# A change to a kernel

A Trainium2 kernel in Tile for eight cores. Each change is traced through the code before it is run; then its result is given, and at the end why.

## The inputs

From the reference program:

~~~python
kernel_name = 'mk_cond_seq_d1_seqx_r2_1c16f7'
~~~

The reference program's inputs, by name, type and shape, before any split over the cores:

~~~text
x: bfloat16 [16, 512, 512]
condB_gatescore: bfloat16 [16]
L0_cond_Wq: bfloat16 [512, 512]
L0_cond_bq: bfloat16 [512]
L0_cond_Wk: bfloat16 [512, 512]
L0_cond_bk: bfloat16 [512]
L0_cond_Wv: bfloat16 [512, 512]
L0_cond_bv: bfloat16 [512]
L0_cond_Wo: bfloat16 [512, 512]
L0_cond_bo: bfloat16 [512]
L0_cond_W1: bfloat16 [512, 2048]
L0_cond_b1: bfloat16 [2048]
L0_cond_W2: bfloat16 [2048, 512]
L0_cond_b2: bfloat16 [512]
L0_cond_gamma1: bfloat16 [512]
L0_cond_beta1: bfloat16 [512]
L0_cond_gamma2: bfloat16 [512]
L0_cond_beta2: bfloat16 [512]
~~~

## The kernel

This version passes the check below.

~~~python
from concourse import mybir
import concourse.bass as bass
import concourse.tile as tile
from concourse.masks import make_identity
from concourse.libnrt import PhysicalAddress, get_dma_mask_from_physical, logical_to_physical_core_id
BF = mybir.dt.bfloat16
F32 = mybir.dt.float32
I32 = mybir.dt.int32
ALU = mybir.AluOpType
ACT = mybir.ActivationFunctionType
AX = mybir.AxisListType
P = 128
T = 512
C = 512
H = 16
DH = 32
FF = 2048
NB = 2
NT = 4
KC = 4
KF = 16
EPS = 1e-5
SCALE = 1.0 / (32.0 ** 0.5)
BOUND = 75.0
OFF = (0, 512, 896, 1152)
WID = (512, 384, 256, 128)
def input_shard_spec():
    ax = ("core_a", "core_b", "hbm")
    return {"x": (ax, None, None), "condB_gatescore": (ax,)}
def kernel(tc, ins, outs):
    nc = tc.nc
    W = {k[len("L0_cond_"):]: v for k, v in ins.items() if k.startswith("L0_cond_")}
    x_in, g_in = ins["x"], ins["condB_gatescore"]
    out = outs[0]
    with (
        tc.sbuf_pool(name="const", bufs=1) as cp,
        tc.sbuf_pool(name="wts", bufs=1) as wp,
        tc.sbuf_pool(name="act", bufs=1) as ap_,
        tc.sbuf_pool(name="work", bufs=2) as wk,
        tc.sbuf_pool(name="small", bufs=4) as sm,
        tc.psum_pool(name="ps_s", bufs=2) as ps_s,
        tc.psum_pool(name="ps_c", bufs=1) as ps_c,
        tc.psum_pool(name="ps_m", bufs=3) as ps_m,
    ):
        at_cm = tc.sbuf_pool(name="attn", bufs=1)
        at = at_cm.__enter__()
        xs = [[ap_.tile([P, C], BF, name=f"x{b}{i}") for i in range(NT)] for b in range(NB)]
        for i in range(NT):
            nc.sync.dma_start(out=xs[0][i][:], in_=x_in[0, i * P:(i + 1) * P, :])
        def load_w(nme, kc, n, eng):
            t = (at if nme in ("Wq", "Wk", "Wv") else wp).tile([P, kc, n], BF, name=f"w_{nme}")
            eng.dma_start(out=t[:], in_=W[nme].rearrange("(k p) n -> p k n", p=P))
            return t
        Wq = load_w("Wq", KC, C, nc.sync)
        Wk = load_w("Wk", KC, C, nc.sync)
        Wv = load_w("Wv", KC, C, nc.sync)
        vec = cp.tile([40, P], BF, name="vec")
        rows = {}
        r0 = 0
        for nme, n in (("gamma1", 4), ("beta1", 4), ("bq", 4), ("bk", 4), ("gamma2", 4), ("beta2", 4), ("b1", 16)):
            nc.gpsimd.dma_start(out=vec[r0:r0 + n, :], in_=W[nme].rearrange("(r p) -> r p", p=P))
            rows[nme] = r0
            r0 += n
        gate = cp.tile([P, NB], BF, name="gate")
        nc.gpsimd.dma_start(out=gate[:], in_=g_in[:].partition_broadcast(P))
        bvb = cp.tile([P, C], BF, name="bvb")
        nc.gpsimd.dma_start(out=bvb[:], in_=W["bv"][:].partition_broadcast(P))
        bob = cp.tile([P, C], BF, name="bob")
        nc.gpsimd.dma_start(out=bob[:], in_=W["bo"][:].partition_broadcast(P))
        b2b = cp.tile([P, C], BF, name="b2b")
        nc.gpsimd.dma_start(out=b2b[:], in_=W["b2"][:].partition_broadcast(P))
        for i in range(NT):
            nc.sync.dma_start(out=xs[1][i][:], in_=x_in[1, i * P:(i + 1) * P, :])
        Wo = load_w("Wo", KC, C, nc.sync)
        W1 = load_w("W1", KC, FF, nc.sync)
        W2 = load_w("W2", KF, C, nc.sync)
        ident = cp.tile([P, P], BF, name="ident")
        make_identity(nc, ident[:])
        nhalf = cp.tile([P, 1], F32, name="nhalf")
        nc.gpsimd.memset(nhalf[:], -0.5)
        sel = cp.tile([P, 4], BF, name="sel")
        nc.gpsimd.memset(sel[:], 0.0)
        for hh in range(4):
            nc.gpsimd.memset(sel[32 * hh:32 * hh + 32, hh:hh + 1], 1.0)
        ones16 = cp.tile([H, P], BF, name="ones16")
        nc.gpsimd.memset(ones16[:], 1.0)
        colv = cp.tile([P, 40], F32, name="colv")
        pt = ps_m.tile([P, 512], BF, name="pm")
        nc.tensor.transpose(pt[:, 0:40], vec[:], ident[0:40, 0:40])
        nc.vector.tensor_copy(colv[:], pt[:, 0:40])
        def col(nme, k):
            return colv[:, rows[nme] + k:rows[nme] + k + 1]
        gf = cp.tile([P, NB], F32, name="gf")
        nc.gpsimd.tensor_copy(gf[:], gate[:])
        omg = cp.tile([P, NB], F32, name="omg")
        nc.gpsimd.tensor_scalar(omg[:], gf[:], -1.0, 1.0, ALU.mult, ALU.add)
        QT = [at.tile([P, KC, T], BF, name=f"QT{b}") for b in range(NB)]
        KT = [at.tile([P, KC, T], BF, name=f"KT{b}") for b in range(NB)]
        V = [at.tile([P, NT, H, DH + 1], BF, name=f"V{b}") for b in range(NB)]
        ctx = [at.tile([P, NT, H, DH], BF, name=f"ctx{b}") for b in range(NB)]
        for b in range(NB):
            nc.gpsimd.memset(V[b][:, :, :, DH:DH + 1], 1.0)
        def layernorm(src, dst):
            st = sm.tile([P, 6], F32, name="bn_st")
            nc.vector.bn_stats(st[:], src)
            mv = sm.tile([P, 2], F32, name="bn_mv")
            nc.vector.bn_aggr(mv[:], st[:])
            ve = sm.tile([P, 1], F32, name="bn_ve")
            nc.gpsimd.tensor_scalar(ve[:], mv[:, 1:2], EPS, None, ALU.add)
            rs = sm.tile([P, 1], F32, name="bn_rs")
            nc.gpsimd.tensor_tensor(rs[:], ve[:], nhalf[:], ALU.pow)
            nc.vector.tensor_scalar(dst, src, mv[:, 0:1], rs[:], ALU.subtract, ALU.mult)
        def transpose_chunks(srcs, gname, bname, dst):
            def mk(k):
                def f():
                    p = ps_m.tile([P, 512], BF, name="pm")
                    for i in range(NT):
                        nc.tensor.transpose(p[:, i * P:(i + 1) * P], srcs[i][:, k * P:(k + 1) * P], ident[:])
                    nc.vector.tensor_scalar(dst[:, k, :], p[:], col(gname, k), col(bname, k), ALU.mult, ALU.add)
                return f
            return [mk(k) for k in range(KC)]
        safe_scale = [None] * NB
        bad_i = [None] * NB
        def qkv_chunks(b):
            st = {}
            def ln():
                st["xn"] = []
                for i in range(NT):
                    t = wk.tile([P, C], BF, name="xn", bufs=5)
                    layernorm(xs[b][i][:], t[:])
                    st["xn"].append(t)
                st["hT"] = wk.tile([P, KC, T], BF, name="hT", bufs=3)
                st["tr"] = transpose_chunks(st["xn"], "gamma1", "beta1", st["hT"])
            chunks = [(lambda k=k: st["tr"][k]()) for k in range(KC)]
            pend = []
            def sel_mm():
                which, g, sq = pend.pop(0)
                nrm = st["nrm"]
                for i in range(NT):
                    nc.tensor.matmul(nrm[:, i, which, 4 * g:4 * g + 4], lhsT=sq[:, i * P:(i + 1) * P], rhs=sel[:],
                                     start=True, stop=True)
            def qk(which, g):
                if which == 0 and g == 0:
                    st["nrm"] = ps_m.tile([P, NT, 2, H], F32, name="pm")
                Wm, bn, dst = ((Wq, "bq", QT[b]), (Wk, "bk", KT[b]))[which]
                hT = st["hT"]
                p = ps_m.tile([P, 512], F32, name="pm")
                for k in range(KC):
                    nc.tensor.matmul(p[:], lhsT=Wm[:, k, g * P:(g + 1) * P], rhs=hT[:, k, :],
                                     start=(k == 0), stop=(k == KC - 1))
                if b == 0 and which == 1:
                    nc.scalar.activation(dst[:, g, :], p[:], ACT.Identity, bias=col(bn, g))
                else:
                    nc.vector.tensor_scalar(dst[:, g, :], p[:], col(bn, g), None, ALU.add)
                sq = at.tile([P, T], BF, name="sq", bufs=3)
                if b == 0:
                    nc.scalar.activation(sq[:], p[:], ACT.Square, bias=col(bn, g))
                else:
                    nc.gpsimd.tensor_tensor(sq[:], dst[:, g, :], dst[:, g, :], ALU.mult)
                if len(pend) == 2:
                    sel_mm()
                pend.append((which, g, sq))
            def v(i):
                if i == 1:
                    while pend:
                        sel_mm()
                    nmx = sm.tile([P, 2, H], BF, name="nmx")
                    nc.vector.tensor_reduce(nmx[:], st["nrm"][:].rearrange("p i w h -> p w h i"), AX.X, ALU.max)
                    st["nmx"] = nmx
                if i == 2:
                    pt = ps_m.tile([P, 2, P], BF, name="pm")
                    for w in range(2):
                        nc.tensor.transpose(pt[0:H, w, :], st["nmx"][:, w, :], ident[:])
                    nmax = sm.tile([H, 2], F32, name="nmax")
                    nc.vector.tensor_reduce(nmax[:], pt[0:H], AX.X, ALU.max)
                    prod = sm.tile([H, 1], F32, name="nprod")
                    nc.vector.tensor_tensor(prod[:], nmax[:, 0:1], nmax[:, 1:2], ALU.mult)
                    bad = sm.tile([H, 1], BF, name="nbad")
                    nc.vector.tensor_scalar(bad[:], prod[:], (BOUND / SCALE) ** 2, None, ALU.is_gt)
                    st["bad"] = bad
                if i == 3:
                    pc = ps_m.tile([P, 512], F32, name="pm")
                    nc.tensor.matmul(pc[:, 0:1], lhsT=ones16[:], rhs=st["bad"][:], start=True, stop=True)
                    ss = cp.tile([P, 1], F32, name=f"safe{b}")
                    nc.vector.tensor_scalar(ss[:], pc[:, 0:1], 0.5, SCALE, ALU.is_lt, ALU.mult)
                    safe_scale[b] = ss
                    bi = cp.tile([1, 1], I32, name=f"bad{b}")
                    nc.vector.tensor_scalar(bi[:], pc[0:1, 0:1], 0.5, None, ALU.is_gt)
                    bad_i[b] = bi
                hT = st["hT"]
                p = ps_m.tile([P, 512], F32, name="pm")
                for k in range(KC):
                    nc.tensor.matmul(p[:], lhsT=hT[:, k, i * P:(i + 1) * P], rhs=Wv[:, k, :],
                                     start=(k == 0), stop=(k == KC - 1))
                nc.vector.tensor_tensor(V[b][:, i, :, 0:DH], p[:].rearrange("p (h d) -> p h d", h=H),
                                        bvb[:].rearrange("p (h d) -> p h d", h=H), ALU.add)
            chunks += [(lambda w=w, g=g: qk(w, g)) for w in range(2) for g in range(4)]
            chunks += [(lambda i=i: v(i)) for i in range(NT)]
            return ln, chunks
        last_exp = [None]
        last_mask = {}
        def after(inst, prev, why):
            tc.add_manual_dep(inst.ins, prev.ins.name,
                              mybir.DependencyInfo(mybir.DependencyClass.NoSync, mybir.DependencyReason.SCHED_ONLY),
                              reason=why)
        def attn_visits(b):
            pts = {}
            def score(p_, unit):
                g, pr = divmod(p_, 2)
                if unit[0] == 0:
                    pts[p_] = at.tile([P, 2, 1280], BF, name="pT", bufs=3)
                pt_ = pts[p_]
                s = ps_s.tile([P, 2, 512], F32, name="s")
                o0 = OFF[unit[0]]
                w = sum(WID[j] for j in unit)
                for j in unit:
                    for hh in range(2):
                        q = 32 * (2 * pr + hh)
                        o = OFF[j] - o0
                        nc.tensor.matmul(s[:, hh, o:o + WID[j]],
                                         lhsT=KT[b][q:q + 32, g, j * P:(j + 1) * P],
                                         rhs=QT[b][q:q + 32, g, j * P:T],
                                         start=True, stop=True)
                e = nc.scalar.activation(pt_[:, :, o0:o0 + w], s[:, :, 0:w], ACT.Exp, scale=safe_scale[b][:])
                last_exp[0] = e
                for j in unit:
                    blk = pt_[:, :, OFF[j]:OFF[j] + P]
                    last_mask[b, g] = nc.gpsimd.affine_select(out=blk, in_=blk, compare_op=ALU.is_ge, fill=0.0, base=0,
                                                              pattern=[[0, 2], [1, P]], channel_multiplier=-1)
            def av(p_):
                g, pr = divmod(p_, 2)
                pt_ = pts.pop(p_)
                c = ps_c.tile([P, NT, 2, DH + 1], F32, name="c")
                h0 = 4 * g + 2 * pr
                for i in range(NT):
                    for hh in range(2):
                        for j in range(i + 1):
                            o = OFF[j] + (i - j) * P
                            nc.tensor.matmul(c[:, i, hh, :], lhsT=pt_[:, hh, o:o + P], rhs=V[b][:, j, h0 + hh, :],
                                             start=(j == 0), stop=(j == i))
                r = sm.tile([P, NT, 2, 1], F32, name="rl")
                nc.vector.reciprocal(r[:], c[:, :, :, DH:DH + 1])
                nc.vector.tensor_tensor(ctx[b][:, :, h0:h0 + 2, :], c[:, :, :, 0:DH],
                                        r[:].broadcast_to([P, NT, 2, DH]), ALU.mult)
            vis = []
            for p_ in range(8):
                def va(p_=p_):
                    score(p_, (0,))
                    score(p_, (1,))
                def vb(p_=p_):
                    score(p_, (2, 3))
                    if p_ > 0:
                        av(p_ - 1)
                vis += [va, vb]
            return vis, lambda: av(7)
        def exact_attn(b):
            rv = nc.values_load(bad_i[b][:], min_val=0, max_val=1)
            with tc.If(rv > 0):
                for h in range(H):
                    g, q = h // 4, 32 * (h % 4)
                    for i in range(NT):
                        kw = (i + 1) * P
                        s = ps_m.tile([P, 512], F32, name="pm")
                        nc.tensor.matmul(s[:, 0:kw], lhsT=QT[b][q:q + 32, g, i * P:(i + 1) * P],
                                         rhs=KT[b][q:q + 32, g, 0:kw], start=True, stop=True)
                        sb = wk.tile([P, 512], F32, name="ex_s", bufs=1)
                        nc.vector.tensor_scalar(sb[:, 0:kw], s[:, 0:kw], SCALE, None, ALU.mult)
                        nc.gpsimd.affine_select(out=sb[:, i * P:kw], in_=sb[:, i * P:kw], compare_op=ALU.is_ge,
                                                fill=-3.0e38, base=0, pattern=[[-1, P]], channel_multiplier=1)
                        m = sm.tile([P, 1], F32, name="ex_m")
                        nc.vector.tensor_reduce(m[:], sb[:, 0:kw], AX.X, ALU.max)
                        nc.vector.tensor_scalar(sb[:, 0:kw], sb[:, 0:kw], m[:], -1.0e4, ALU.subtract, ALU.max)
                        pe = wk.tile([P, 512], BF, name="ex_p", bufs=1)
                        nc.scalar.activation(pe[:, 0:kw], sb[:, 0:kw], ACT.Exp)
                        pt = ps_m.tile([P, 512], BF, name="pm")
                        for j in range(i + 1):
                            nc.tensor.transpose(pt[:, j * P:(j + 1) * P], pe[:, j * P:(j + 1) * P], ident[:])
                        pts = wk.tile([P, 512], BF, name="ex_t", bufs=1)
                        nc.vector.tensor_copy(pts[:, 0:kw], pt[:, 0:kw])
                        cc_ = ps_m.tile([P, 512], F32, name="pm")
                        for j in range(i + 1):
                            nc.tensor.matmul(cc_[:, 0:DH + 1], lhsT=pts[:, j * P:(j + 1) * P], rhs=V[b][:, j, h, :],
                                             start=(j == 0), stop=(j == i))
                        r = sm.tile([P, 1], F32, name="ex_r")
                        nc.vector.reciprocal(r[:], cc_[:, DH:DH + 1])
                        nc.vector.tensor_scalar(ctx[b][:, i, h, :], cc_[:, 0:DH], r[:], None, ALU.mult)
        rr = {}
        h2T = {}
        def oproj_chunks(b):
            st = {"xn": []}
            def init():
                st["cT"] = wk.tile([P, KC, T], BF, name="cT")
                gb = wk.tile([P, C], F32, name="gb", bufs=1)
                nc.gpsimd.tensor_tensor(gb[:], bob[:], b2b[:], ALU.add)
                nc.gpsimd.tensor_scalar(gb[:], gb[:], gf[:, b:b + 1], None, ALU.mult)
                for i in range(NT):
                    r_ = wk.tile([P, C], F32, name="rr", bufs=8)
                    nc.gpsimd.tensor_tensor(r_[:], xs[b][i][:], gb[:], ALU.add)
                    rr[b, i] = r_
            def tr(i):
                p = ps_m.tile([P, 512], BF, name="pm")
                src = ctx[b][:, i].rearrange("p h d -> p (h d)")
                for k in range(KC):
                    nc.tensor.transpose(p[:, k * P:(k + 1) * P], src[:, k * P:(k + 1) * P], ident[:])
                nc.vector.tensor_copy(st["cT"][:, :, i * P:(i + 1) * P], p[:].rearrange("p (k t) -> p k t", k=KC))
            def mm(i):
                xb = wk.tile([P, C], F32, name="xb", bufs=2)
                nc.gpsimd.tensor_tensor(xb[:], xs[b][i][:], bob[:], ALU.add)
                p = ps_m.tile([P, 512], F32, name="pm")
                for k in range(KC):
                    nc.tensor.matmul(p[:], lhsT=st["cT"][:, k, i * P:(i + 1) * P], rhs=Wo[:, k, :],
                                     start=(k == 0), stop=(k == KC - 1))
                t = wk.tile([P, C], F32, name="x1", bufs=3)
                nc.vector.tensor_tensor(t[:], p[:], xb[:], ALU.add)
                nc.vector.scalar_tensor_tensor(rr[b, i][:], p[:], gf[:, b:b + 1], rr[b, i][:], ALU.mult, ALU.add)
                n = wk.tile([P, C], BF, name="xn", bufs=5)
                layernorm(t[:], n[:])
                st["xn"].append(n)
                if i == NT - 1:
                    h2T[b] = wk.tile([P, KC, T], BF, name="hT", bufs=3)
                    st["tr"] = transpose_chunks(st["xn"], "gamma2", "beta2", h2T[b])
            trs = [(lambda i=i: tr(i)) for i in range(NT)]
            mms = [(lambda i=i: mm(i)) for i in range(NT)]
            t2 = [(lambda k=k: st["tr"][k]()) for k in range(KC)]
            return init, trs, mms, t2
        gT = {0: [], 1: []}
        pair = [None]
        def ff1_chunk(b, f, bulk):
            if f % 4 == 0:
                gT[b].append(wk.tile([P, 4, T], BF, name="gT", bufs=6))
            gt = gT[b][f // 4]
            if bulk:
                p = ps_m.tile([P, 512], F32, name="pm")[:]
            else:
                if f % 2 == 0:
                    pair[0] = ps_s.tile([P, 2, 512], F32, name="s")
                p = pair[0][:, f % 2, :]
            for k in range(KC):
                nc.tensor.matmul(p, lhsT=W1[:, k, f * P:(f + 1) * P], rhs=h2T[b][:, k, :],
                                 start=(k == 0), stop=(k == KC - 1))
            if bulk:
                nc.vector.tensor_scalar(gt[:, f % 4, :], p, col("b1", f), None, ALU.add)
                if f % 4 == 3:
                    return gt
            else:
                e = nc.scalar.activation(gt[:, f % 4, :], p, ACT.Gelu, bias=col("b1", f))
                after(e, last_exp[0], "act table order")
        osb = {}
        def ff2_chunk(b, i):
            o = ap_.tile([P, C], BF, name=f"o{b}{i}")
            p = ps_m.tile([P, 512], F32, name="pm")
            for f in range(KF):
                nc.tensor.matmul(p[:], lhsT=gT[b][f // 4][:, f % 4, i * P:(i + 1) * P], rhs=W2[:, f, :],
                                 start=(f == 0), stop=(f == KF - 1))
            nc.vector.scalar_tensor_tensor(o[:], p[:], gf[:, b:b + 1], rr[b, i][:], ALU.mult, ALU.add)
            osb[b, i] = o
        with tc.manual_schedule(engines={mybir.EngineType.PE}):
            ln0, a0 = qkv_chunks(0)
            ln1, a1 = qkv_chunks(1)
            ln0()
            for f in a0:
                f()
            ln1()
            s0, s0_end = attn_visits(0)
            for i, f in enumerate(s0):
                f()
                a1[i]()
            init0, tr0, mm0, t20 = oproj_chunks(0)
            init1, tr1, mm1, t21 = oproj_chunks(1)
            s1, s1_end = attn_visits(1)
            s1[0]()
            s0_end()
            s1[1]()
            exact_attn(0)
            init0()
            n = 2
            for f in tr0:
                f()
            for i in range(0, 4, 2):
                s1[n]()
                n += 1
                mm0[i]()
                mm0[i + 1]()
            for i in range(3):
                s1[n]()
                n += 1
            for f in t20[0:2]:
                f()
            s1[n]()
            n += 1
            for f in t20[2:4]:
                f()
            bulk = []
            f = 0
            while n < 16:
                s1[n]()
                n += 1
                g_ = ff1_chunk(0, f, True)
                if g_ is not None:
                    bulk.append(g_)
                f += 1
            NBULK = 12
            g_ = ff1_chunk(0, f, True)
            f += 1
            s1_end()
            while f < NBULK:
                g_ = ff1_chunk(0, f, True)
                if g_ is not None:
                    bulk.append(g_)
                f += 1
            for gt in bulk:
                e = nc.scalar.activation(gt[:], gt[:], ACT.Gelu)
                after(e, last_exp[0], "act table order")
            exact_attn(1)
            init1()
            for c_ in tr1:
                c_()
            for c_ in mm1:
                c_()
            while f < KF:
                ff1_chunk(0, f, False)
                f += 1
            ff2_chunk(0, 0)
            for c_ in t21:
                c_()
            for i in range(1, 4):
                ff2_chunk(0, i)
            for f in range(KF):
                ff1_chunk(1, f, False)
            for i in range(NT):
                ff2_chunk(1, i)
        at_cm.__exit__(None, None, None)
        ev_cm = tc.sbuf_pool(name="every", bufs=1, reuse_waits="tile")
        evp = ev_cm.__enter__()
        every = {}
        for b in range(NB):
            for i in range(NT):
                every[b, i] = evp.tile([P, 8, C], BF, name=f"ev{b}{i}")
        outv = out.rearrange("(r b) (i p) c -> b i p r c", b=NB, p=P)
        keys = [(b, i) for b in range(NB) for i in range(NT)]
        with tc.collective(replica_groups=[list(range(8))], shared_outs=[every[k][:] for k in keys], sems=8) as cc:
            for arm in tc.SwitchCoreId([mybir.EngineType.Pool, mybir.EngineType.SP], n=128):
                rank = arm.logical % 8
                base = arm.logical - rank
                tgt = logical_to_physical_core_id(base, arm.node_id_4, trn_type="TRN2")
                if rank == 0:
                    total = sum(
                        bin(get_dma_mask_from_physical(
                            logical_to_physical_core_id(base + r, arm.node_id_4, trn_type="TRN2"), tgt)).count("1")
                        for r in range(1, 8))
                    cc.wait_entry_barrier(synchronizes=[])
                    for n, k in enumerate(keys):
                        nc.sync.dma_start(out=outv[k[0], k[1], :, 0, :], in_=osb[k][:])
                        cc.wait_inc(cc.sems[n], total, acquire=[every[k][:]])
                        nc.sync.dma_start(out=outv[k[0], k[1], :, 1:8, :], in_=every[k][:, 1:8, :])
                else:
                    pa = PhysicalAddress.from_phys(tgt)
                    mask = get_dma_mask_from_physical(arm.pa.phys, tgt)
                    for n, k in enumerate(keys):
                        cc.remote_dma(every[k][:, rank, :], osb[k][:], remote_sem=cc.sems[n], pid=pa.pnc,
                                      routing_id=pa.rid, dma_engine_mask=mask)
        ev_cm.__exit__(None, None, None)
~~~

## The check

Each version is built for the chip and then run in the instruction-level simulator with its race detector on. The run must end, and the outputs must be finite and agree with the reference within bounds. A version can fail by a data race, a semaphore race, a deadlock, NaN or inf, wrong values, a read of memory that it has not written, or a refusal by the build. The simulator fills memory that was never written with NaN and refuses most reads of bytes that still belong to an earlier tile. Tile gives a tile its slot at its first write; tiles of one tag take their slots in the order in which the code first writes them, while other ready work may be reordered; a deadlock over slots is found when the kernel is built.

## Change 1, to the kernel above

~~~diff
--- before.py
+++ after.py
@@ -38,12 +38,15 @@
         tc.sbuf_pool(name="act", bufs=1) as ap_,
         tc.sbuf_pool(name="work", bufs=2) as wk,
         tc.sbuf_pool(name="small", bufs=4) as sm,
-        tc.psum_pool(name="ps_s", bufs=2) as ps_s,
+        tc.psum_pool(name="ps_m", bufs=3) as ps_m,
         tc.psum_pool(name="ps_c", bufs=1) as ps_c,
-        tc.psum_pool(name="ps_m", bufs=3) as ps_m,
     ):
         at_cm = tc.sbuf_pool(name="attn", bufs=1)
         at = at_cm.__enter__()
+        ps_s_cm = tc.psum_pool(name="ps_s", bufs=2)
+        ps_s = ps_s_cm.__enter__()
+        order = tc.manual_schedule(engines={mybir.EngineType.PE, mybir.EngineType.Pool})
+        order.__enter__()
         xs = [[ap_.tile([P, C], BF, name=f"x{b}{i}") for i in range(NT)] for b in range(NB)]
         for i in range(NT):
             nc.sync.dma_start(out=xs[0][i][:], in_=x_in[0, i * P:(i + 1) * P, :])
@@ -54,21 +57,6 @@
         Wq = load_w("Wq", KC, C, nc.sync)
         Wk = load_w("Wk", KC, C, nc.sync)
         Wv = load_w("Wv", KC, C, nc.sync)
-        vec = cp.tile([40, P], BF, name="vec")
-        rows = {}
-        r0 = 0
-        for nme, n in (("gamma1", 4), ("beta1", 4), ("bq", 4), ("bk", 4), ("gamma2", 4), ("beta2", 4), ("b1", 16)):
-            nc.gpsimd.dma_start(out=vec[r0:r0 + n, :], in_=W[nme].rearrange("(r p) -> r p", p=P))
-            rows[nme] = r0
-            r0 += n
-        gate = cp.tile([P, NB], BF, name="gate")
-        nc.gpsimd.dma_start(out=gate[:], in_=g_in[:].partition_broadcast(P))
-        bvb = cp.tile([P, C], BF, name="bvb")
-        nc.gpsimd.dma_start(out=bvb[:], in_=W["bv"][:].partition_broadcast(P))
-        bob = cp.tile([P, C], BF, name="bob")
-        nc.gpsimd.dma_start(out=bob[:], in_=W["bo"][:].partition_broadcast(P))
-        b2b = cp.tile([P, C], BF, name="b2b")
-        nc.gpsimd.dma_start(out=b2b[:], in_=W["b2"][:].partition_broadcast(P))
         for i in range(NT):
             nc.sync.dma_start(out=xs[1][i][:], in_=x_in[1, i * P:(i + 1) * P, :])
         Wo = load_w("Wo", KC, C, nc.sync)
@@ -77,38 +65,64 @@
         ident = cp.tile([P, P], BF, name="ident")
         make_identity(nc, ident[:])
         nhalf = cp.tile([P, 1], F32, name="nhalf")
-        nc.gpsimd.memset(nhalf[:], -0.5)
+        nc.vector.memset(nhalf[:], -0.5)
+        epsc = cp.tile([P, 1], F32, name="epsc")
+        nc.vector.memset(epsc[:], EPS)
         sel = cp.tile([P, 4], BF, name="sel")
-        nc.gpsimd.memset(sel[:], 0.0)
+        nc.vector.memset(sel[:], 0.0)
         for hh in range(4):
-            nc.gpsimd.memset(sel[32 * hh:32 * hh + 32, hh:hh + 1], 1.0)
+            nc.vector.memset(sel[32 * hh:32 * hh + 32, hh:hh + 1], 1.0)
         ones16 = cp.tile([H, P], BF, name="ones16")
-        nc.gpsimd.memset(ones16[:], 1.0)
-        colv = cp.tile([P, 40], F32, name="colv")
-        pt = ps_m.tile([P, 512], BF, name="pm")
-        nc.tensor.transpose(pt[:, 0:40], vec[:], ident[0:40, 0:40])
-        nc.vector.tensor_copy(colv[:], pt[:, 0:40])
+        nc.vector.memset(ones16[:], 1.0)
+        rows = {}
+        def load_vecs(names):
+            n = sum(c for _, c in names)
+            vec = cp.tile([n, P], BF, name=f"vec{names[0][0]}")
+            colv = cp.tile([P, n], F32, name=f"col{names[0][0]}")
+            r0 = 0
+            for nme, c in names:
+                nc.gpsimd.dma_start(out=vec[r0:r0 + c, :], in_=W[nme].rearrange("(r p) -> r p", p=P))
+                rows[nme] = (colv, r0)
+                r0 += c
+            def to_cols():
+                pt = ps_m.tile([P, 512], BF, name="pm")
+                nc.tensor.transpose(pt[:, 0:n], vec[:], ident[0:n, 0:n])
+                nc.vector.tensor_copy(colv[:], pt[:, 0:n])
+            return to_cols
+        cols1 = load_vecs((("gamma1", 4), ("beta1", 4), ("bq", 4), ("bk", 4)))
+        bvb = cp.tile([P, C], BF, name="bvb")
+        nc.gpsimd.dma_start(out=bvb[:], in_=W["bv"][:].partition_broadcast(P))
+        gate = cp.tile([P, NB], BF, name="gate")
+        nc.gpsimd.dma_start(out=gate[:], in_=g_in[:].partition_broadcast(P))
+        bob = cp.tile([P, C], BF, name="bob")
+        nc.gpsimd.dma_start(out=bob[:], in_=W["bo"][:].partition_broadcast(P))
+        b2b = cp.tile([P, C], BF, name="b2b")
+        nc.gpsimd.dma_start(out=b2b[:], in_=W["b2"][:].partition_broadcast(P))
+        cols2 = load_vecs((("gamma2", 4), ("beta2", 4), ("b1", 16)))
         def col(nme, k):
-            return colv[:, rows[nme] + k:rows[nme] + k + 1]
+            t, r0 = rows[nme]
+            return t[:, r0 + k:r0 + k + 1]
         gf = cp.tile([P, NB], F32, name="gf")
         nc.gpsimd.tensor_copy(gf[:], gate[:])
-        omg = cp.tile([P, NB], F32, name="omg")
-        nc.gpsimd.tensor_scalar(omg[:], gf[:], -1.0, 1.0, ALU.mult, ALU.add)
         QT = [at.tile([P, KC, T], BF, name=f"QT{b}") for b in range(NB)]
         KT = [at.tile([P, KC, T], BF, name=f"KT{b}") for b in range(NB)]
         V = [at.tile([P, NT, H, DH + 1], BF, name=f"V{b}") for b in range(NB)]
         ctx = [at.tile([P, NT, H, DH], BF, name=f"ctx{b}") for b in range(NB)]
         for b in range(NB):
             nc.gpsimd.memset(V[b][:, :, :, DH:DH + 1], 1.0)
-        def layernorm(src, dst):
+        def layernorm(src, dst, on_act=False):
             st = sm.tile([P, 6], F32, name="bn_st")
             nc.vector.bn_stats(st[:], src)
             mv = sm.tile([P, 2], F32, name="bn_mv")
             nc.vector.bn_aggr(mv[:], st[:])
             ve = sm.tile([P, 1], F32, name="bn_ve")
-            nc.gpsimd.tensor_scalar(ve[:], mv[:, 1:2], EPS, None, ALU.add)
             rs = sm.tile([P, 1], F32, name="bn_rs")
-            nc.gpsimd.tensor_tensor(rs[:], ve[:], nhalf[:], ALU.pow)
+            if on_act:
+                nc.scalar.activation(ve[:], mv[:, 1:2], ACT.Sqrt, bias=epsc[:])
+                nc.vector.reciprocal(rs[:], ve[:])
+            else:
+                nc.gpsimd.tensor_scalar(ve[:], mv[:, 1:2], EPS, None, ALU.add)
+                nc.gpsimd.tensor_tensor(rs[:], ve[:], nhalf[:], ALU.pow)
             nc.vector.tensor_scalar(dst, src, mv[:, 0:1], rs[:], ALU.subtract, ALU.mult)
         def transpose_chunks(srcs, gname, bname, dst):
             def mk(k):
@@ -127,7 +141,7 @@
                 st["xn"] = []
                 for i in range(NT):
                     t = wk.tile([P, C], BF, name="xn", bufs=5)
-                    layernorm(xs[b][i][:], t[:])
+                    layernorm(xs[b][i][:], t[:], on_act=(b == 0))
                     st["xn"].append(t)
                 st["hT"] = wk.tile([P, KC, T], BF, name="hT", bufs=3)
                 st["tr"] = transpose_chunks(st["xn"], "gamma1", "beta1", st["hT"])
@@ -253,47 +267,59 @@
                         av(p_ - 1)
                 vis += [va, vb]
             return vis, lambda: av(7)
+        def exact_block(b, qk, g, hh, i):
+            q, kw = 32 * hh, (i + 1) * P
+            s = ps_m.tile([P, 512], F32, name="pm")
+            nc.tensor.matmul(s[:, 0:kw], lhsT=qk[q:q + 32, 0, i * P:(i + 1) * P], rhs=qk[q:q + 32, 1, 0:kw],
+                             start=True, stop=True)
+            sb = wk.tile([P, 512], F32, name="ex_s", bufs=1)
+            nc.vector.tensor_scalar(sb[:, 0:kw], s[:, 0:kw], SCALE, None, ALU.mult)
+            nc.gpsimd.affine_select(out=sb[:, i * P:kw], in_=sb[:, i * P:kw], compare_op=ALU.is_ge,
+                                    fill=-1.0e38, base=0, pattern=[[-1, P]], channel_multiplier=1)
+            m = sm.tile([P, 1], F32, name="ex_m")
+            nc.vector.tensor_reduce(m[:], sb[:, 0:kw], AX.X, ALU.max)
+            nc.vector.tensor_scalar(sb[:, 0:kw], sb[:, 0:kw], m[:], -1.0e4, ALU.subtract, ALU.max)
+            pe = wk.tile([P, 512], BF, name="ex_p", bufs=1)
+            nc.scalar.activation(pe[:, 0:kw], sb[:, 0:kw], ACT.Exp)
+            pt = ps_m.tile([P, 512], BF, name="pm")
+            for j in range(i + 1):
+                nc.tensor.transpose(pt[:, j * P:(j + 1) * P], pe[:, j * P:(j + 1) * P], ident[:])
+            pts = wk.tile([P, 512], BF, name="ex_t", bufs=1)
+            nc.vector.tensor_copy(pts[:, 0:kw], pt[:, 0:kw])
+            c = ps_m.tile([P, 512], F32, name="pm")
+            for j in range(i + 1):
+                nc.tensor.matmul(c[:, 0:DH + 1], lhsT=pts[:, j * P:(j + 1) * P],
+                                 rhs=V[b][:, j, bass.ds(4 * g + hh, 1), :].rearrange("p a d -> p (a d)"),
+                                 start=(j == 0), stop=(j == i))
+            r = sm.tile([P, 1], F32, name="ex_r")
+            nc.vector.reciprocal(r[:], c[:, DH:DH + 1])
+            nc.vector.tensor_scalar(ctx[b][:, i, bass.ds(4 * g + hh, 1), :].rearrange("p a d -> p (a d)"),
+                                    c[:, 0:DH], r[:], None, ALU.mult)
         def exact_attn(b):
             rv = nc.values_load(bad_i[b][:], min_val=0, max_val=1)
             with tc.If(rv > 0):
-                for h in range(H):
-                    g, q = h // 4, 32 * (h % 4)
-                    for i in range(NT):
-                        kw = (i + 1) * P
-                        s = ps_m.tile([P, 512], F32, name="pm")
-                        nc.tensor.matmul(s[:, 0:kw], lhsT=QT[b][q:q + 32, g, i * P:(i + 1) * P],
-                                         rhs=KT[b][q:q + 32, g, 0:kw], start=True, stop=True)
-                        sb = wk.tile([P, 512], F32, name="ex_s", bufs=1)
-                        nc.vector.tensor_scalar(sb[:, 0:kw], s[:, 0:kw], SCALE, None, ALU.mult)
-                        nc.gpsimd.affine_select(out=sb[:, i * P:kw], in_=sb[:, i * P:kw], compare_op=ALU.is_ge,
-                                                fill=-3.0e38, base=0, pattern=[[-1, P]], channel_multiplier=1)
-                        m = sm.tile([P, 1], F32, name="ex_m")
-                        nc.vector.tensor_reduce(m[:], sb[:, 0:kw], AX.X, ALU.max)
-                        nc.vector.tensor_scalar(sb[:, 0:kw], sb[:, 0:kw], m[:], -1.0e4, ALU.subtract, ALU.max)
-                        pe = wk.tile([P, 512], BF, name="ex_p", bufs=1)
-                        nc.scalar.activation(pe[:, 0:kw], sb[:, 0:kw], ACT.Exp)
-                        pt = ps_m.tile([P, 512], BF, name="pm")
-                        for j in range(i + 1):
-                            nc.tensor.transpose(pt[:, j * P:(j + 1) * P], pe[:, j * P:(j + 1) * P], ident[:])
-                        pts = wk.tile([P, 512], BF, name="ex_t", bufs=1)
-                        nc.vector.tensor_copy(pts[:, 0:kw], pt[:, 0:kw])
-                        cc_ = ps_m.tile([P, 512], F32, name="pm")
-                        for j in range(i + 1):
-                            nc.tensor.matmul(cc_[:, 0:DH + 1], lhsT=pts[:, j * P:(j + 1) * P], rhs=V[b][:, j, h, :],
-                                             start=(j == 0), stop=(j == i))
-                        r = sm.tile([P, 1], F32, name="ex_r")
-                        nc.vector.reciprocal(r[:], cc_[:, DH:DH + 1])
-                        nc.vector.tensor_scalar(ctx[b][:, i, h, :], cc_[:, 0:DH], r[:], None, ALU.mult)
+                with tc.For_i(0, 4, 1) as g:
+                    qk = wk.tile([P, 2, T], BF, name="ex_qk", bufs=1)
+                    nc.vector.tensor_copy(qk[:, 0:1, :], QT[b][:, bass.ds(g, 1), :])
+                    nc.vector.tensor_copy(qk[:, 1:2, :], KT[b][:, bass.ds(g, 1), :])
+                    for hh in range(4):
+                        for i in range(NT):
+                            exact_block(b, qk, g, hh, i)
         rr = {}
         h2T = {}
         def oproj_chunks(b):
             st = {"xn": []}
             def init():
                 st["cT"] = wk.tile([P, KC, T], BF, name="cT")
+            def prep():
+                st["xb"] = []
                 gb = wk.tile([P, C], F32, name="gb", bufs=1)
                 nc.gpsimd.tensor_tensor(gb[:], bob[:], b2b[:], ALU.add)
                 nc.gpsimd.tensor_scalar(gb[:], gb[:], gf[:, b:b + 1], None, ALU.mult)
                 for i in range(NT):
+                    xb = wk.tile([P, C], F32, name="xb", bufs=4)
+                    nc.gpsimd.tensor_tensor(xb[:], xs[b][i][:], bob[:], ALU.add)
+                    st["xb"].append(xb)
                     r_ = wk.tile([P, C], F32, name="rr", bufs=8)
                     nc.gpsimd.tensor_tensor(r_[:], xs[b][i][:], gb[:], ALU.add)
                     rr[b, i] = r_
@@ -304,8 +330,7 @@
                     nc.tensor.transpose(p[:, k * P:(k + 1) * P], src[:, k * P:(k + 1) * P], ident[:])
                 nc.vector.tensor_copy(st["cT"][:, :, i * P:(i + 1) * P], p[:].rearrange("p (k t) -> p k t", k=KC))
             def mm(i):
-                xb = wk.tile([P, C], F32, name="xb", bufs=2)
-                nc.gpsimd.tensor_tensor(xb[:], xs[b][i][:], bob[:], ALU.add)
+                xb = st["xb"][i]
                 p = ps_m.tile([P, 512], F32, name="pm")
                 for k in range(KC):
                     nc.tensor.matmul(p[:], lhsT=st["cT"][:, k, i * P:(i + 1) * P], rhs=Wo[:, k, :],
@@ -322,9 +347,9 @@
             trs = [(lambda i=i: tr(i)) for i in range(NT)]
             mms = [(lambda i=i: mm(i)) for i in range(NT)]
             t2 = [(lambda k=k: st["tr"][k]()) for k in range(KC)]
-            return init, trs, mms, t2
+            return init, prep, trs, mms, t2
         gT = {0: [], 1: []}
-        pair = [None]
+        ps_f = [None]
         def ff1_chunk(b, f, bulk):
             if f % 4 == 0:
                 gT[b].append(wk.tile([P, 4, T], BF, name="gT", bufs=6))
@@ -332,9 +357,7 @@
             if bulk:
                 p = ps_m.tile([P, 512], F32, name="pm")[:]
             else:
-                if f % 2 == 0:
-                    pair[0] = ps_s.tile([P, 2, 512], F32, name="s")
-                p = pair[0][:, f % 2, :]
+                p = ps_f[0].tile([P, 512], F32, name="f")[:]
             for k in range(KC):
                 nc.tensor.matmul(p, lhsT=W1[:, k, f * P:(f + 1) * P], rhs=h2T[b][:, k, :],
                                  start=(k == 0), stop=(k == KC - 1))
@@ -354,81 +377,92 @@
                                  start=(f == 0), stop=(f == KF - 1))
             nc.vector.scalar_tensor_tensor(o[:], p[:], gf[:, b:b + 1], rr[b, i][:], ALU.mult, ALU.add)
             osb[b, i] = o
-        with tc.manual_schedule(engines={mybir.EngineType.PE}):
-            ln0, a0 = qkv_chunks(0)
-            ln1, a1 = qkv_chunks(1)
-            ln0()
-            for f in a0:
-                f()
-            ln1()
-            s0, s0_end = attn_visits(0)
-            for i, f in enumerate(s0):
-                f()
-                a1[i]()
-            init0, tr0, mm0, t20 = oproj_chunks(0)
-            init1, tr1, mm1, t21 = oproj_chunks(1)
-            s1, s1_end = attn_visits(1)
-            s1[0]()
-            s0_end()
-            s1[1]()
-            exact_attn(0)
-            init0()
-            n = 2
-            for f in tr0:
-                f()
-            for i in range(0, 4, 2):
-                s1[n]()
-                n += 1
-                mm0[i]()
-                mm0[i + 1]()
-            for i in range(3):
-                s1[n]()
-                n += 1
-            for f in t20[0:2]:
-                f()
+        ln0, a0 = qkv_chunks(0)
+        ln1, a1 = qkv_chunks(1)
+        init0, prep0, tr0, mm0, t20 = oproj_chunks(0)
+        init1, prep1, tr1, mm1, t21 = oproj_chunks(1)
+        s0, s0_end = attn_visits(0)
+        s1, s1_end = attn_visits(1)
+        ln0()
+        cols1()
+        for i, f in enumerate(a0):
+            f()
+            if i == 4:
+                prep0()
+            if i == 9:
+                cols2()
+            if i == 12:
+                ln1()
+        for i, f in enumerate(s0):
+            f()
+            a1[i]()
+        s1[0]()
+        s0_end()
+        s1[1]()
+        prep1()
+        exact_attn(0)
+        init0()
+        n = 2
+        for f in tr0:
+            f()
+        for i in range(0, 4, 2):
             s1[n]()
             n += 1
-            for f in t20[2:4]:
-                f()
-            bulk = []
-            f = 0
-            while n < 16:
-                s1[n]()
-                n += 1
-                g_ = ff1_chunk(0, f, True)
-                if g_ is not None:
-                    bulk.append(g_)
-                f += 1
-            NBULK = 12
+            mm0[i]()
+            mm0[i + 1]()
+        for i in range(3):
+            s1[n]()
+            n += 1
+        for f in t20[0:2]:
+            f()
+        s1[n]()
+        n += 1
+        for f in t20[2:4]:
+            f()
+        bulk = []
+        f = 0
+        while n < 16:
+            s1[n]()
+            n += 1
             g_ = ff1_chunk(0, f, True)
+            if g_ is not None:
+                bulk.append(g_)
             f += 1
-            s1_end()
-            while f < NBULK:
-                g_ = ff1_chunk(0, f, True)
-                if g_ is not None:
-                    bulk.append(g_)
-                f += 1
-            for gt in bulk:
-                e = nc.scalar.activation(gt[:], gt[:], ACT.Gelu)
-                after(e, last_exp[0], "act table order")
-            exact_attn(1)
-            init1()
-            for c_ in tr1:
-                c_()
-            for c_ in mm1:
-                c_()
-            while f < KF:
-                ff1_chunk(0, f, False)
-                f += 1
-            ff2_chunk(0, 0)
-            for c_ in t21:
-                c_()
-            for i in range(1, 4):
-                ff2_chunk(0, i)
-            for f in range(KF):
-                ff1_chunk(1, f, False)
-            for i in range(NT):
-                ff2_chunk(1, i)
+        NBULK = 12
+        g_ = ff1_chunk(0, f, True)
+        f += 1
+        s1_end()
+        ps_s_cm.__exit__(None, None, None)
+        ps_f_cm = tc.psum_pool(name="ps_f", bufs=4, reuse_waits="tile")
+        ps_f[0] = ps_f_cm.__enter__()
+        while f < NBULK:
+            g_ = ff1_chunk(0, f, True)
+            if g_ is not None:
+                bulk.append(g_)
+            f += 1
+        for gt in bulk:
+            e = nc.scalar.activation(gt[:], gt[:], ACT.Gelu)
+            after(e, last_exp[0], "act table order")
+        exact_attn(1)
+        init1()
+        for c_ in tr1:
+            c_()
+        for c_ in mm1:
+            c_()
+        while f < KF:
+            ff1_chunk(0, f, False)
+            f += 1
+        ff2_chunk(0, 0)
+        for c_ in t21:
+            c_()
+        for i in range(1, 4):
+            ff2_chunk(0, i)
+        for f in range(KF):
+            ff1_chunk(1, f, False)
+        for i in range(NT):
+            ff2_chunk(1, i)
+        order.__exit__(None, None, None)
+        ps_f_cm.__exit__(None, None, None)
         at_cm.__exit__(None, None, None)
         ev_cm = tc.sbuf_pool(name="every", bufs=1, reuse_waits="tile")
         evp = ev_cm.__enter__()
~~~

### Trace

1. Hunks in order.
 - PSUM pools: `ps_m` (3) and `ps_c` (1) come first; `ps_s` (2) is entered by hand. `order` now holds PE and Pool in code order for the whole body.
 - Constants: small memsets move to Vector, `epsc` is new, and `vec`/`colv` split into 16-row and 24-row halves.
 - `layernorm`: a Sqrt plus reciprocal branch is used for b = 0 in `qkv_chunks`.
 - `exact_attn`: a `For_i` over g with tile `ex_qk`; the fill becomes -1.0e38.
 - `oproj_chunks`: `xb` moves from `mm` into `prep`, tag `xb`, bufs 2 to 4.
 - `ff1_chunk`: `ps_f` (4 banks) replaces pairs from `ps_s`.
 - Main sequence: `prep0` at i == 4, `cols2` at 9, `ln1` at 12, `prep1` before `exact_attn(0)`.

2. PSUM banks. `ps_m` has 3 tiles of 2048 B, so 3 banks. `c` is 4·2·33·4 = 1056 B, so 1 bank. `s` is 4096 B, so 2 slots make 4 banks. The sum is 8 of 8. `ps_f` opens after `ps_s_cm.__exit__`, with 4 × 1 bank. The last `ps_s` user is s1[15], called before that exit; `s1_end` runs only `av(7)`, which uses `ps_c`. The sum stays at 8.

3. Vectors. `cols1` carries 4+4+4+4 = 16 rows and transposes with `ident[0:16, 0:16]`; `cols2` carries 4+4+16 = 24. `rows[nme] = (colv, r0)` keeps the tile, so `col("b1", 15)` reads column 8+15 = 23 of 24. `cols1()` runs before `a0[0]`, the first reader of gamma1. `cols2` runs at i = 9, before any gamma2 or b1 reader. Every column is written before it is read.

4. Layernorm for b = 0. Sqrt(var + eps) with `bias=epsc[:]` ([P,1] F32, written by `nc.vector.memset(epsc[:], EPS)`), then the Vector reciprocal. The Trainium skill advises this pair, in the other order, in place of Rsqrt. The values keep their meaning.

5. Exact branch. `ex_qk` copies group g of QT and KT, and `qk[q:q + 32, 0, ...]` selects the head at q = 32·hh. For g = 0, hh = 0 that is head 0; for g = 3, hh = 3 it is head 15, matching `4 * g + hh`. The fill -1.0e38 is finite, and the subtraction is clipped at -1.0e4. The head arithmetic agrees with the removed code.

6. Main sequence, early part. Pool in code order: `prep0` takes `gb`, four `xb` slots and four of the eight `rr` slots. Its sources are `bob`, `b2b`, `gf` and `xs[0]`, all loaded by then. `ln1` at i = 12 needs four `xn` slots of five; the b = 0 tiles are freed by transposes at i = 0..3. In the s0 loop, Pool alternates masks with the `sq` products of `a1`. `sq` has 3 slots; two are pending when the third is written, and `sel_mm` frees the oldest before the fourth. Nothing sticks here.

7. Does `prep1` have slots? Its first instruction rewrites `gb` (1 slot); the readers of the old `gb` are the `rr` adds of `prep0`, earlier on Pool, so that is free. Next comes `xb = wk.tile([P, C], F32, name="xb", bufs=4)` with its first write on Pool. All four slots hold batch 0's tiles from `prep0`.

8. Who frees them? The only reader is `nc.vector.tensor_tensor(t[:], p[:], xb[:], ALU.add)` in `mm(i)`. For slot 0 that is `mm0[0]`, called after `exact_attn(0)`, `init0`, the four `tr0` and `s1[2]`. So Pool must wait at `prep1`'s first `xb` until `mm0[0]` has run on Vector.

9. Can `mm0[0]` run while Pool waits? Its matmul reads `cT`, written by `tr0`, which reads `ctx[0]`. The If in `exact_attn(0)` writes `ctx[0]` and also stands before `tr0` on PE, which is in code order. That block contains `nc.gpsimd.affine_select(...)` on `sb`, so Pool takes part in it, and an If is scheduled as one unit. Pool is now in `manual_schedule`, so the block stands behind `prep1` on Pool.

10. The loop is therefore: `prep1` first `xb` write → release by `mm0[0]` → `tr0` → If of `exact_attn(0)` → Pool past `prep1`. Could Pool reorder around it? Before the change Pool was not in the engine set; now it is. Could the not-taken branch escape? The block must still be placed on the engines at build. Batch 0's `rr` does not interfere, since 4 + 4 = 8 slots. The shortage is only in `xb`: 8 tiles, 4 slots, the second four wanted before the first four are read. The cycle holds on every schedule.

11. SBUF space, in bytes per partition with 32 B rounding. const: 512 + 160 + 3072 + 256 + 256 + 9·32 = 4544. wts: 36864. act: 16384. work: 5120 + 12288 + 2048 + 1024 + 1024 + 2048 + 8192 + 2048 + 16384 + 8192 + 6144 + 24576 = 89088. small: 384·4 = 1536. attn: 12288 + 16384 + 8448 + 8192 + 3072 + 15360 = 63744. The sum is 212160, against 224 − 16 KiB = 212992, so the body fits by 832 B.

12. The later `every` pool is 8·8192 = 65536 and replaces attn: 148416 + 65536 = 213952, above 212992 by 960 B. Without rounding, const is about 4300 and small 632, which gives 212804, just inside. The Trainium skill gives the usable size only as approximately 208 KiB, so a space refusal is possible but hangs on rounding and the exact limit.

13. Remaining places. `ps_f` with 4 slots serves the non-bulk chunks in code order, each freed by its Gelu. `omg` had no reader. `ps_f_cm` exits before `at_cm`. The collective tail is unchanged.

14. Ranking: the `xb` slot cycle around `prep1` follows from printed lines on every schedule and is met in the body. The space overrun belongs to the tail pool and is uncertain by under 1 KiB. The forecast is a deadlock over slots, found when the kernel is built.

Verdict before the run: it deadlocks (chance of passing: 5 in 100).

### Result

The version was refused by the build.

~~~text
ValueError: Not enough space for pool "every" with 64 kb per partition, max_allocated=0 in MemoryType.SB. There was 62.90625 kb per partition left
Pool allocated at kernel.py:519
~~~

## Trying a fix

Step 12: `every` needs 64 kb, 62.90625 kb remains, so 1120 B lack. Moving 2048-byte `gb` into `attn`, closed before `every`, supplies them. Steps 7 to 10: the `xb` slot cycle, likely hidden behind this refusal; `prep1` must follow all four `mm0` readers.

~~~diff
--- before.py
+++ after.py
@@ -314,5 +314,5 @@
             def prep():
                 st["xb"] = []
-                gb = wk.tile([P, C], F32, name="gb", bufs=1)
+                gb = at.tile([P, C], F32, name="gb", bufs=1)
                 nc.gpsimd.tensor_tensor(gb[:], bob[:], b2b[:], ALU.add)
                 nc.gpsimd.tensor_scalar(gb[:], gb[:], gf[:, b:b + 1], None, ALU.mult)
@@ -400,5 +400,4 @@
         s0_end()
         s1[1]()
-        prep1()
         exact_attn(0)
         init0()
@@ -411,4 +410,5 @@
             mm0[i]()
             mm0[i + 1]()
+        prep1()
         for i in range(3):
             s1[n]()
~~~

`every` then finds 64.90625 kb for its 64, and the body's sum is unchanged, since `gb` only changes pools. With `prep1` after the `mm0` loop, every `xb` slot is read earlier in code order, and `rr` still needs 8 of 8. `gb` is last used on Pool before `at_cm` exits. The remaining risk is a fault in the dynamic `For_i` branch or its register offsets, which the refusal may have hidden. Chance of passing: 77 in 100.

The patched version passed the check.

The pass confirms the space cure: `gb` in `attn` makes room for `every`. The patched version was not run on a chip. No run tested the `prep1` move alone, so the cycle rests on the code. It gives up `prep1` ahead of `exact_attn(0)`. "`prep1` must follow all four `mm0` readers" is too strong: directly ahead of `mm0[3]`, Vector's adds still free every `xb` slot. Cutting `x1` to 2 slots would also save 2048 B.

## Why change 1 failed

At its entry a pool must fit beside all pools still open; the message gives the room that was left, the code gives the sizes. Before the change `every` had about 5280 B to spare; `xb` (4096), `ex_qk` (2048) and the split `vec` (256) used 6400. For `xb`, with Pool and PE in code order, the read that frees a slot must not depend on work that stands behind the write that waits for it; before, `mm` wrote its own `xb` and Pool could be reordered.

On a chip. The build refuses this version, so no program exists and nothing reaches a chip.

The trace in hindsight. Step 12 reached the cause and discarded it: "148416 + 65536 = 213952, above 212992 by 960 B", then "Without rounding ... 212804, just inside". Padding is part of how tiles are placed, so the unrounded sum was not an open alternative; the padded sum exceeds even the full 224 − 16 KiB.

Step 14 then ranked the slot cycle first as "met in the body". An earlier place in the code does not decide which of two faults the build reports, and nothing printed shows in which order the build looks for them. Step 11's margin of 832 B is likely nearer 672 B under the limit that the message implies.

The cycle of steps 7 to 10 follows from the printed lines, but the first run stopped at the space refusal, and the patched version removes both faults at once. No run therefore showed the cycle by itself.

To carry over. When a change adds slots or tiles to pools that stay open beside a large late pool, sum them with the 32 B padding at that pool's entry and let that sum decide. A suspected slot deadlock does not set such an overrun aside: the build may report the space instead, as it did here.
